# A change to a kernel

A Trainium2 kernel in raw Bass. Each change is traced through the code before it is run; then its result is given, and at the end why.

## The inputs

From the reference program:

~~~python
kernel_name = 'mk_seq_preln_d1_jaxref_r4_56402a'
_drawn_inputs = setup_inputs
def setup_inputs(seed: int=0):
    np.random.seed(seed)
    _w = jnp.asarray
    def _L0_attn_setup():
        import jax, jax.numpy as jnp
        import numpy as np
        EMBED_DIM = 512
        NUM_HEADS = 32
        HEAD_DIM = EMBED_DIM // NUM_HEADS
        BATCH = 2
        SEQ_LEN = 512
        key = jax.random.key(seed)
        ks = jax.random.split(key, 5)
        scale = 1.0 / np.sqrt(EMBED_DIM)
        x = jax.random.normal(ks[0], (BATCH, SEQ_LEN, EMBED_DIM), dtype=jnp.float32)
        Wq = jax.random.normal(ks[1], (EMBED_DIM, EMBED_DIM), dtype=jnp.float32) * scale
        Wk = jax.random.normal(ks[2], (EMBED_DIM, EMBED_DIM), dtype=jnp.float32) * scale
        Wv = jax.random.normal(ks[3], (EMBED_DIM, EMBED_DIM), dtype=jnp.float32) * scale
        Wo = jax.random.normal(ks[4], (EMBED_DIM, EMBED_DIM), dtype=jnp.float32) * scale
        return {'x': x, 'Wq': Wq, 'Wk': Wk, 'Wv': Wv, 'Wo': Wo}
    _L0_attn_in = _L0_attn_setup()
    def _L0_ffn_setup():
        import jax, jax.numpy as jnp
        import numpy as np
        HIDDEN = 512
        INTER = 1376
        LUT_SIZE = 16
        def _ghost_linear(x, idx, lut):
            w = lut[idx]
            return jnp.einsum('bsh,oh->bso', x, w)
        key = jax.random.key(seed)
        k_x, k_lut, k_g, k_u, k_d = jax.random.split(key, 5)
        x = jax.random.normal(k_x, (2, 1024, HIDDEN), dtype=jnp.float32)
        lut = jax.random.normal(k_lut, (LUT_SIZE,), dtype=jnp.float32) * 0.02
        gate_idx = jax.random.randint(k_g, (INTER, HIDDEN), 0, LUT_SIZE, dtype=jnp.int32)
        up_idx = jax.random.randint(k_u, (INTER, HIDDEN), 0, LUT_SIZE, dtype=jnp.int32)
        down_idx = jax.random.randint(k_d, (HIDDEN, INTER), 0, LUT_SIZE, dtype=jnp.int32)
        return {'x': x, 'lut': lut, 'gate_idx': gate_idx, 'up_idx': up_idx, 'down_idx': down_idx}
    _L0_ffn_in = _L0_ffn_setup()
    _d = {'L0_attn_x': _L0_attn_in['x'], 'L0_attn_Wq': _L0_attn_in['Wq'], 'L0_attn_Wk': _L0_attn_in['Wk'], 'L0_attn_Wv': _L0_attn_in['Wv'], 'L0_attn_Wo': _L0_attn_in['Wo'], 'L0_ffn_lut': _L0_ffn_in['lut'], 'L0_ffn_gate_idx': _L0_ffn_in['gate_idx'], 'L0_ffn_up_idx': _L0_ffn_in['up_idx'], 'L0_ffn_down_idx': _L0_ffn_in['down_idx']}
    _x0 = _d['L0_attn_x']
    _d['L0_attn_x'] = jax.random.normal(jax.random.fold_in(jax.random.key(seed), 1), (2, 2048, 512), dtype=_x0.dtype)
    del _x0
    return _d
def setup_inputs(seed=0):
    import zlib
    import numpy as np
    out = dict(_drawn_inputs(seed))
    spreads = {}
    factors = {}
    for name, (base, spread) in spreads.items():
        noise = np.random.default_rng([zlib.crc32(name.encode()), seed]).standard_normal(out[name].shape)
        drawn = base * np.exp(spread * noise) if base else spread * noise
        out[name] = jnp.asarray(drawn.astype(out[name].dtype))
    for name, factor in factors.items():
        out[name] = (out[name] * factor).astype(out[name].dtype)
    return out
~~~

## The kernel

This version passes the check below. Parts that the changes do not touch are left out, as marked.

~~~python
from contextlib import ExitStack
import concourse.bass as bass
from concourse import mybir
from concourse.alu_op_type import AluOpType as ALU
ACT = mybir.ActivationFunctionType
AX_X = mybir.AxisListType.X
F32 = mybir.dt.float32
F32R = mybir.dt.float32r
BF16 = mybir.dt.bfloat16
I16 = mybir.dt.int16
I32 = mybir.dt.int32
U8 = mybir.dt.uint8
P = 128
# ... lines 14 to 17 left out
def preln_attention_ghost_ffn(nc, x_in, wq_in, wk_in, wv_in, wo_in, lut_in, gate_in, up_in, down_in, out):
    B, S, D = x_in.shape
    I = gate_in.shape[0]
    LUT = lut_in.shape[0]
    K = D // P
    T = 4
    BT = T * P
    NG = B * S // BT
    GB = S // BT
    C = -(-I // P)
    HALF = LUT // 2
    HIGH_BIT = 3
    SCALE = 1.0 / float((D // 32) ** 0.5)
    def rows(c):
# ... lines 32 to 37 stand in the diff
    xb_dram = x_in.rearrange("b s d -> (b s) d").rearrange("(n p t) d -> n p t d", p=P, t=T)
    ob_dram = out.rearrange("b s d -> (b s) d").rearrange("(n p t) d -> n p t d", p=P, t=T)
    ctx = ExitStack()
    with ctx:
        base = 16512
        def at(name, kib, shape, dt):
            return nc.alloc_sbuf_tensor_at(name, shape, dt, offset=base + int(kib * KIB))
        def sem(name):
            return ctx.enter_context(nc.semaphore(name))
# ... lines 47 to 62 left out
        mat_x = [(at(f"mat_x_hi{b}", 60 + 32 * b, [P, K, D], F32R), at(f"mat_x_lo{b}", 68 + 32 * b, [P, K, D], F32R)) for b in range(B)]
# ... lines 64 to 67 left out
        full = [at(f"full{i}", 180 + 2 * i, [P, D], F32) for i in range(2)]
        xg = [at(f"xg{i}", kib, [P, T, D], F32) for i, kib in enumerate((76, 84, 156))]
        xg_hi = [at(f"xg_hi{i}", 108 + 4 * i, [P, D], F32R) for i in range(4)]
        xg_lo = [at(f"xg_lo{i}", 110 + 4 * i, [P, D], F32R) for i in range(4)]
        xg_n = [at(f"xg_n{i}", 164 + 2 * i, [P, D], F32) for i in range(4)]
# ... lines 73 to 76 left out
        part = [at(f"part{i}", kib, [P, D], F32) for i, kib in enumerate((192, 194, 196, 198, 205.75))]
        high_bit = [at(f"high_bit{i}", 203 + i / 2, [P, D], U8) for i in range(2)]
# ... lines 79 to 82 left out
        lut = at("lut", 204.75, [P, LUT], F32)
        lut_step = at("lut_step", 204.8125, [P, HALF], F32)
# ... lines 85 to 88 left out
        rstd = [at(f"rstd{i}", 205.1875 + i / 16, [P, T], F32) for i in range(2)]
        shift = [at(f"shift{i}", 205.3125 + i / 16, [P, T], F32) for i in range(2)]
        smax = at("smax", 205.4375, [P, 2 * K], F32)
        sbias = at("sbias", 205.5, [P, 2 * K], F32)
        ssum = at("ssum", 205.5625, [P, 2 * K], F32)
        srec = at("srec", 205.625, [P, 2 * K], F32)
        bank = [ctx.enter_context(nc.psum_tensor(f"bank{i}", [P, D], F32)) for i in range(8)]
        idx_dram = nc.dram_tensor("idx_scratch", (U, P, D), U8).ap()
# ... lines 97 to 100 left out
        idx_loaded = [sem(f"idx_loaded{i}") for i in range(8)]
        idx_cast = sem("idx_cast")
        idx_turned = sem("idx_turned")
        idx_laid = sem("idx_laid")
        idx_stored = [sem(f"idx_stored{i}") for i in range(4)]
        idx_back = [sem(f"idx_back{i}") for i in range(3)]
# ... lines 107 to 112 stand in the diff
        mirror_taken = sem("mirror_taken")
        picked_done = sem("picked_done")
        w_hi_done = sem("w_hi_done")
        w_lo_done = sem("w_lo_done")
        xg_loaded = [sem(f"xg_loaded{i}") for i in range(3)]
        xg_stats = sem("xg_stats")
        xg_normed = sem("xg_normed")
        xg_hi_done = sem("xg_hi_done")
        xg_lo_done = sem("xg_lo_done")
        xg_used = sem("xg_used")
        raw_loaded = [sem(f"raw_loaded{i}") for i in range(2)]
# ... lines 124 to 137 stand in the diff
        out_stored = [sem(f"out_stored{i}") for i in range(2)]
        ln1_stats = sem("ln1_stats")
        ln1_done = sem("ln1_done")
        xt_turned = sem("xt_turned")
        xt_hi_done = sem("xt_hi_done")
        xt_lo_done = sem("xt_lo_done")
# ... lines 144 to 158 left out
        GRAM, PROD, SCORE, TURN_V, MIX, FOLD = "gram", "prod", "score", "turn_v", "mix", "fold"
        groups = [(GRAM, 0), (GRAM, 1), (PROD, 0), (PROD, 1), (SCORE, 0), (SCORE, 1),
                  (TURN_V, 0), (MIX, 0), (MIX, 1), (FOLD, 0), (FOLD, 1)]
        number = {g: q for q, g in enumerate(groups)}
        LAST_ITEM = K * len(groups)
# ... lines 164 to 166 left out
        def product_bank(n):
            return bank[4 * (n // K % 2) + n % K]
        def result_of(n):
            (name, b), m = groups[n // K], n % K
            if name == TURN_V:
                return [a[:, :, m * P:(m + 1) * P] for a in wb]
            pair = {GRAM: mat_x[b], SCORE: mat_x[b], PROD: mat_y[b], MIX: mat_y[b],
                    FOLD: (m_hi, m_lo) if b == 0 else wa}[name]
            first = gram_first(m) if name == GRAM else 0
            return [a[:, m, first:] for a in pair]
        def as_result(n, tile):
            name, m = groups[n // K][0], n % K
            if name == TURN_V:
                return tile[:].rearrange("p (k d) -> p k d", k=K)
            return tile[:, gram_first(m):] if name == GRAM else tile[:]
        def gram_first(m):
            return P * min(m, K - 2)
# ... lines 184 to 190 stand in the diff
        M_YZ, M_RX, M_WV, M_RY, M_XZ, M_WX = range(6)
        MERGES = 6
        def merge_count(u, which):
# ... lines 194 to 199 stand in the diff
            for _ in range(min(n, OPS * limit - looked[0])):
                timeline.append(("look", looked[0]))
                looked[0] += 1
                if looked[0] % OPS == 0:
                    timeline.append(("built", looked[0] // OPS - 1))
        def room(n):
            return 15 if n < K * (number[(MIX, 0)] + 1) else 18 if n < K * (number[(FOLD, 0)] + 1) else 24
        idx_per_tile = [1 + (i % 4 == 3) if i < T * GB else (i >= T * GB + 4) + (i == T * NG - 1) for i in range(T * NG)]
        assert sum(idx_per_tile) == U
        MIRROR_AT = T * NG - 4
# ... lines 210 to 220 stand in the diff
                timeline += ([("cast", u + 3)] if u + 3 < U else []) + [("idx", u)]
                u += 1
            timeline.append(("gram", i))
            if T * GB <= i < T * GB + K:
                timeline.append(("take", i - T * GB))
            if 12 <= i < 28 and i % 2 == 0:
                timeline.append(("raw", divmod((i - 12) // 2, K)))
            if i == MIRROR_AT - 1:
# ... lines 229 to 235 stand in the diff
            if n == K * number[(FOLD, 1)]:
                timeline += [("first", "stats1"), ("first", "ln1")]
            timeline.append(("take", n))
            if is_score(n):
                if is_score(n - 1):
                    timeline.append(("norm", n - 1))
                if not is_score(n + 1):
                    timeline.append(("norm", n))
                if n < K * (number[(SCORE, 0)] + 1):
                    timeline.append(("raw", (WO, n % K)))
            if groups[n // K] == (FOLD, 1):
                t = n % K
# ... lines 248 to 254 stand in the diff
        timeline.append(("first", "ln2"))
        look(LOOKS_FIRST[3], U)
        timeline.append(("first", "x2"))
        early = looked[0]
        def late_looks(c):
            if c >= LATE_SLOTS:
                return range(0)
            n = OPS * U - early
            return range(early + n * c // LATE_SLOTS, early + n * (c + 1) // LATE_SLOTS)
        for c in range(1, C):
            assert late_looks(c - 1).stop >= 3 * OPS * (c + 1) or c > LATE_SLOTS or early >= 3 * OPS * (c + 1)
        def built_by(k):
            return [k // OPS] if k % OPS == OPS - 1 else []
        def idx_bank(u):
            return bank[(4 if u < U_HIGH_BANKS else 0) + u % 4][:].bitcast(BF16)
        class Block:
            def __init__(self, j, off):
# ... lines 272 to 275 left out
                self.last = fixed and self.n == NG - 1
                self.parity = off % 2
                self.half = j + off // 2
# ... lines 279 to 285 left out
            def turn_bank(self, t):
                return bank[(6, 4)[self.xt(t)]]
        LN1_STATS, LN1, TURN, LN2 = 1, 2, 3, 8
        FIRST_STATS = 9
        def preparation(b, c):
            if b.last:
                return []
            if b.first:
                return {FIRST_STATS: ["stats1"], C - 1: ["ln1", ("turn", 0), ("turn", 1), "down", ("attend", 0), ("turn", 2),
                        ("attend", 1), ("turn", 3), ("attend", 2), "last down", ("attend", 3), "stats2", "ln2"]}.get(c, [])
# ... lines 296 to 299 left out
            return steps.get(c, [])
        def every_block(eng, run):
            with eng.Fori(0, (NG - 2) // 2) as j:
                run(Block(j, 1))
                run(Block(j, 2))
            run(Block(0, NG - 1))
        blk = ctx.enter_context(nc.Block())
        @blk.sync
        def _(sp):
# ... lines 309 to 323 left out
            def load_raw(w, k):
                r = K * w + k
                if r >= K * WV + 2:
                    sp.wait_ge(product_done, K * number[(TURN_V, 0)] + r - K * WV - 1)
# ... lines 328 to 330 left out
            def load_gram(g):
                if g >= 3:
                    sp.wait_ge(xg_normed, T * (g - 2))
                sp.dma_start(xg[g % 3][:], xb_dram[g]).then_inc(xg_loaded[g % 3], 16)
# ... lines 335 to 341 left out
            for stage, arg in timeline:
                if stage == "idx":
                    if arg + 8 < U:
# ... lines 345 to 347 left out
                if stage == "gram" and arg % T == 2 and arg // T + 3 < NG:
                    load_gram(arg // T + 3)
                if stage == "raw":
                    if arg == (WO, 0):
                        store_idx(U - 1)
# ... lines 353 to 364 left out
            def reload_x(b):
                sp.wait_ge(out_stored[b.parity], 16 * b.half)
                load_x(b)
            def load_m(b):
                sp.wait_ge(attn_done, T * b.n)
                for i, half in enumerate((m_hi, m_lo)):
                    sp.dma_start(flat(half), m_dram[b.half // (GB // 2), i]).then_inc(m_loaded, 16)
            sp.wait_ge(product_done, K * (number[(MIX, 1)] + 1))
            load_x(Block(0, 0))
            for b, pair in enumerate(((m_hi, m_lo), wa)):
                sp.wait_ge(product_lo, K * (number[(FOLD, b)] + 1))
                for i in range(2):
                    sp.dma_start(m_dram[b, i], flat(pair[i])).then_inc(m_stored, 16)
            sp.wait_ge(w_lo_done, U)
# ... lines 379 to 382 left out
            with sp.Fori(0, (NG - 4) // 2) as j:
# ... lines 384 to 388 left out
            load_m(Block(0, NG - 2))
            store(Block(0, NG - 3))
            reload_x(Block(0, NG - 1))
            store(Block(0, NG - 2))
            store(Block(0, NG - 1))
            for i in range(2):
                sp.wait_ge(out_stored[i], 16 * (NG // 2))
        @blk.gpsimd
        def _(pool):
            pool.dma_start(lut[:], lut_in.rearrange("(a n) -> a n", a=1).to_broadcast([P, LUT])).then_inc(lut_loaded, 16)
# ... lines 399 to 403 left out
            for one in (ident, ident_bf):
                pool.affine_select(out=one[:], in_=one[:], compare_op=ALU.not_equal, fill=1.0, base=0,
                                   pattern=[[-1, P]], channel_multiplier=1).then_inc(const_made, 1)
            def low(out_, whole, high):
                return pool.tensor_tensor(out_, whole, high.bitcast(F32), ALU.subtract)
            def weight_low(u):
# ... lines 410 to 416 stand in the diff
                    low(xg_lo[i % 4][:], xg_n[i % 4][:], xg_hi[i % 4][:]).then_inc(xg_lo_done, 1)
                if stage == "raw":
                    w, k = arg
                    r = K * w + k
# ... lines 421 to 431 stand in the diff
                for c in range(C):
                    n = rows(c)
                    pool.wait_ge(h_hi_done, b.count(C, c))
# ... lines 435 to 440 stand in the diff
            every_block(pool, ffn)
        @blk.scalar
        def _(act):
# ... lines 444 to 472 stand in the diff
                if u + 3 < U:
                    fetch_idx(u + 3)
                if u == 15:
                    act.wait_ge(product_done, K * (number[(MIX, 0)] + 1))
                if u == 18:
                    act.wait_ge(product_done, K * (number[(FOLD, 0)] + 1))
                if u == 24:
                    act.wait_ge(product_done, LAST_ITEM)
                if u == 30:
                    act.wait_ge(m_stored, 16 * 2 * B)
                act.copy(w_hi[c][:, kind, :], picked[u % 2][:]).then_inc(w_hi_done, 1)
            def turn_first(step):
                b = Block(0, 0)
                if step == "ln1":
                    for i in range(4):
                        act.wait_ge(idx_stored[i], 16 * ((U - 1 - i) // 4 + 1))
                    normalise(b, xn_first, 0)
# ... lines 490 to 496 stand in the diff
            def normalise(b, into, second):
                stats, done = ((ln1_stats, ln1_done), (ln2_stats, ln2_done))[second]
                act.wait_ge(stats, b.count(1, 0))
                for t in range(T):
                    act.activation(into[:, t, :], x1[b.parity][:, t, :], ACT.Identity, bias=shift[second][:, t:t + 1],
                                   scale=rstd[second][:, t:t + 1]).then_inc(done, 1)
            def x_high(b, t):
# ... lines 504 to 506 left out
                elif b.first and t == 0:
                    act.wait_ge(product_done, K * (number[(TURN_V, 0)] + 1))
                else:
                    act.wait_ge(attn_done, b.count(T, t - (2 if b.between and t else 1)))
                act.copy(xt_hi[b.xt(t)][:].rearrange("p k s -> p (k s)"), b.turn_bank(t)[:]).then_inc(xt_hi_done, 1)
            def x2_high(b):
                if b.first:
                    act.wait_ge(m_stored, 16 * 2 * B)
                for k in range(K):
                    act.wait_ge(x2_turned, b.count(K, k))
                    act.copy(x2t_hi[:, k, :], bank[6 + k % 2][:]).then_inc(x2_hi_done, 1)
            for stage, arg in timeline:
                if stage == "idx":
# ... lines 520 to 527 left out
                    dst = idx_out[u % 4][:].rearrange("p (k i) -> p k i", k=K)
                    if kind < 2:
                        src, dst = src[:, :, 0:n], dst[:, :, 0:n]
                    else:
                        src, dst = src[0:n], dst[0:n]
                    act.copy(dst, src).then_inc(idx_laid, 1)
                    if 4 <= u < 7:
# ... lines 535 to 546 stand in the diff
                    act.copy(xg_hi[i % 4][:], xg_n[i % 4][:]).then_inc(xg_hi_done, 1)
                if stage == "raw":
                    w, k = arg
                    r = K * w + k
                    act.wait_ge(raw_loaded[r % 2], 16 * (r // 2 + 1))
                    if w == WO:
                        act.wait_ge(product_done, K * (number[(PROD, 1)] + 1))
                    act.copy(split_into[w][0][:, k, :], raw[r % 2][:]).then_inc(raw_hi_done, 1)
                if stage == "take":
# ... lines 556 to 587 stand in the diff
                    make_leaves(arg)
                if stage == "built":
                    weight_high(arg)
                if stage == "first":
                    turn_first(arg)
            def ffn(b):
                for c in range(C):
                    n = rows(c)
# ... lines 596 to 598 left out
                    act.activation(h_gate[0:n, :], bank[4][0:n, :], ACT.Silu).then_inc(silu_done, 1)
# ... lines 600 to 606 left out
                    act.copy(h_hi[c % 2][0:n, :], h_full[0:n, :]).then_inc(h_hi_done, 1)
                    if b.first:
                        for k in late_looks(c):
                            make_leaves(k)
                            for u in built_by(k):
                                weight_high(u)
                    for step in preparation(b, c):
                        if step == "ln1":
                            act.wait_ge(x2_turned, b.count(K, K - 1))
                            normalise(b.next(), xn, 0)
                        elif step == "ln2":
                            act.wait_ge(xt_turned, b.next().count(T, T - 1))
                            normalise(b.next(), xn, 1)
                        elif step[0] == "turn":
                            x_high(b.next(), step[1])
# ... lines 622 to 626 left out
        def _(pe):
            def products(out_, terms):
                last = None
                for i, ((lh, ll), (rh, rl)) in enumerate(terms):
                    for j, (a, b) in enumerate(((lh, rh), (ll, rh), (lh, rl))):
                        last = pe.matmul(out_, a, b, start=(i == 0 and j == 0), stop=(i == len(terms) - 1 and j == 2))
                return last
# ... lines 634 to 640 stand in the diff
                    pe.wait_ge(silu_done, C)
                else:
                    pe.wait_ge(xt_lo_done, b.count(T, t - (2 if b.between else 1)))
                for k in range(K):
                    last = pe.transpose(b.turn_bank(t)[:, k * P:(k + 1) * P], source[:, t, k * P:(k + 1) * P], ident[:])
                last.then_inc(xt_turned, 1)
            def attend(b, t):
                pe.wait_ge(xt_lo_done, b.count(T, t))
                if b.first and t == 0:
                    pe.wait_ge(product_lo, K * (number[(FOLD, 0)] + 1))
                if t:
                    pe.wait_ge(x1_done, b.count(T, t - 1))
                if not (isinstance(b.n, int) and b.n < 2):
                    pe.wait_ge(m_loaded, 32 * b.half)
                hi, lo = xt_hi[b.xt(t)], xt_lo[b.xt(t)]
                products(bank[7][:], [((hi[:, k, :], lo[:, k, :]), (m_hi[:, k, :], m_lo[:, k, :]))
                                      for k in range(K)]).then_inc(attn_done, 1)
            def turn_x2(b, source, k):
# ... lines 659 to 662 left out
                for t in range(T):
                    last = pe.transpose(bank[6 + k % 2][:, t * P:(t + 1) * P], source[:, t, k * P:(k + 1) * P], ident[:])
                last.then_inc(x2_turned, 1)
            operands = {PROD: (mat_x, wa), SCORE: (wb, mat_y), MIX: (mat_x, wa), FOLD: (wb, mat_y)}
            before = {PROD: GRAM, SCORE: PROD, MIX: SCORE, FOLD: MIX}
            weight = {PROD: WK, SCORE: WQ, MIX: WO}
            pe.wait_ge(const_made, 4)
            for stage, arg in timeline:
                if stage == "idx":
                    u, c, kind = arg, arg // 3, arg % 3
                    n = rows(c)
                    pe.wait_ge(idx_cast, u + 1)
# ... lines 675 to 683 stand in the diff
                            last = pe.transpose(turned[:, k * P:k * P + n], idx_bf[u % 4][0:n, k * P:(k + 1) * P], ident_bf[0:n, 0:n])
                        else:
                            last = pe.transpose(turned[0:n, k * P:(k + 1) * P], idx_bf[u % 4][:, k * P:k * P + n], ident_bf[:])
                    last.then_inc(idx_turned, 1)
                if stage == "gram":
                    i, batch = arg, arg // (T * GB)
                    if i == T * GB:
                        pe.wait_ge(idx_laid, U_HIGH_BANKS)
                    pe.wait_ge(xg_lo_done, i + 1)
                    start, stop = i % (T * GB) == 0, i % (T * GB) == T * GB - 1
                    hi, lo = xg_hi[i % 4], xg_lo[i % 4]
                    for m in range(K):
                        rows_of, cols = slice(m * P, (m + 1) * P), slice(gram_first(m), D)
                        for j, (a, b) in enumerate(((hi, hi), (lo, hi), (hi, lo))):
                            last = pe.matmul(bank[4 * batch + m][:, cols], a[:, rows_of], b[:, cols],
                                             start=start and j == 0, stop=stop and j == 2)
                        if stop:
                            last.then_inc(product_done, 1)
                    if not stop:
                        last.then_inc(xg_used, 1)
                    elif i + 4 < T * NG:
                        pe.wait_ge(product_done, K * (batch + 1))
                        pe.sem_inc(xg_used, 1)
# ... lines 707 to 713 stand in the diff
                    for i, half in enumerate(mat_x[b]):
                        source = half[:].bitcast(F32)
                        for j, (row, col) in enumerate(pairs):
                            pe.transpose(bank[4 * b + i][:, j * P:(j + 1) * P], source[:, row, col * P:(col + 1) * P], ident[:])
                        last = pe.transpose(bank[4 * b + 2][:, i * P:(i + 1) * P], source[:, 0, P:2 * P], ident[:])
                    last.then_inc(mirrored, 1)
                if stage == "product":
# ... lines 721 to 730 stand in the diff
                        for k in range(K):
                            last = pe.transpose(product_bank(n)[:, k * P:(k + 1) * P], raw[r % 2][:, k * P:(k + 1) * P], ident[:])
                        last.then_inc(product_done, 1)
                        continue
                    left, right = operands[name]
                    left = left[b] if name in (PROD, MIX) else left
                    right = right if name in (PROD, MIX) else right[b]
                    pe.wait_ge(product_lo, K * (number[(before[name], b)] + 1))
                    if name in weight:
                        pe.wait_ge(raw_lo_done, K * (weight[name] + 1))
                    else:
                        pe.wait_ge(product_lo, K * (number[(TURN_V, 0)] + 1))
                    products(product_bank(n)[:], [([a[:, k, m * P:(m + 1) * P] for a in left], [a[:, k, :] for a in right])
                                                  for k in range(K)]).then_inc(product_done, 1)
                if stage == "first":
# ... lines 746 to 752 left out
            def ffn(b):
                def down(c):
                    n = rows(c)
                    pe.wait_ge(h_lo_done, b.count(C, c))
                    if c == 0 and not b.first:
                        pe.wait_ge(y_added, b.count(T, -1))
# ... lines 759 to 765 stand in the diff
                        w = w_hi[c][0:n, 2, :], w_lo[c][0:n, 2, :]
                        for j, (a, x) in enumerate(((hi, w[0]), (lo, w[0]), (hi, w[1]))):
                            last = pe.matmul(bank[t][:], a, x, start=(c == 0 and j == 0), stop=(c == C - 1 and j == 2))
                    last.then_inc(down_done, 1)
                for c in range(C):
                    n = rows(c)
                    if c == 0:
                        pe.wait_ge(x2_lo_done, b.count(K, K - 1))
                    for kind, done, read in ((0, gate_done, silu_done), (1, up_done, h_done)):
# ... lines 775 to 778 left out
                        products(bank[4 + kind][0:n, :],
                                 [([w[c][:, kind, k * P:k * P + n] for w in (w_hi, w_lo)], (x2t_hi[:, k, :], x2t_lo[:, k, :]))
                                  for k in range(K)]).then_inc(done, 1)
                    for step in preparation(b, c):
                        if step[0] == "turn":
                            turn_x(b.next(), xn, step[1])
                        elif step[0] == "attend":
                            attend(b.next(), step[1])
                        elif step == "down":
                            down(c - 1)
                        elif step == "last down":
# ... lines 790 to 803 left out
        def _(dve):
            class Steps:
                base, n = 0, 0
            def step(ins):
# ... lines 808 to 812 left out
            def norm_stats(x, which, done):
                for t in range(T):
                    last = dve.bn_stats(bn[:, t, :], x[:, t, :])
                need(step(last))
# ... lines 817 to 819 left out
                need(step(last))
                need(step(dve.tensor_scalar(var[:], mv[:, :, 1], EPS, None, ALU.add)))
                y = rstd[which]
                need(step(dve.tensor_scalar(y[:].bitcast(I32), var[:].bitcast(I32), -0.5, RSQRT_SEED, ALU.mult, ALU.add)))
                for _ in range(NEWTON):
                    need(step(dve.tensor_tensor(tmp[:], y[:], y[:], ALU.mult)))
                    need(step(dve.scalar_tensor_tensor(out=tmp[:], in0=tmp[:], scalar=-0.5, in1=var[:], op0=ALU.mult, op1=ALU.mult)))
                    need(step(dve.scalar_tensor_tensor(out=y[:], in0=tmp[:], scalar=1.5, in1=y[:], op0=ALU.add, op1=ALU.mult)))
                dve.scalar_tensor_tensor(out=shift[which][:], in0=mv[:, :, 0], scalar=-1.0, in1=y[:], op0=ALU.mult,
                                         op1=ALU.mult).then_inc(done, 1)
# ... lines 830 to 834 left out
            def find_bit(u, bit):
                return step(dve.tensor_scalar(bit_mask[bit][:].bitcast(I16), idx_in[u % 3][:].bitcast(I16), pairs_of(1 << bit),
                                              None, ALU.bitwise_and))
            def find_high(u):
                dve.wait_ge(idx_back[u % 3], 16 * (u // 3 + 1))
                if u >= 2:
                    dve.wait_ge(leaf_made, leaf_count(u - 2, 6))
                dve.tensor_scalar(high_bit[u % 2][:].bitcast(I16), idx_in[u % 3][:].bitcast(I16), HIGH_BIT, pairs_of(1),
                                  ALU.logical_shift_right, ALU.bitwise_and).then_inc(high_made, 1)
            def leaf_0(u):
                dve.wait_ge(high_made, u + 1)
                if u >= 2:
                    dve.wait_ge(w_lo_done, u - 1)
                return step(dve.tensor_scalar(picked[u % 2][:], high_bit[u % 2][:], lut_step[:, 0:1], lut[:, 0:1],
                                              ALU.mult, ALU.add))
            def look_up():
                x, y, z, w, v = part
# ... lines 852 to 855 left out
                for u in range(U):
                    r, more = picked[u % 2], u + 1 < U
                    need(ready)
                    dve.wait_ge(leaf_made, leaf_count(u, 3))
                    merge(0, y, z).then_inc(merged, 1)
                    yield
# ... lines 862 to 868 stand in the diff
                    merge(1, r, y).then_inc(merged, 1)
                    yield
                    dve.wait_ge(leaf_made, leaf_count(u, 6))
                    merge(0, x, z).then_inc(merged, 1)
                    yield
                    if more:
                        find_high(u + 1)
                    yield
                    dve.wait_ge(merged, merge_count(u, M_XZ))
                    merge(1, w, x).then_inc(merged, 1)
# ... lines 879 to 885 left out
                    dve.wait_ge(merged, merge_count(u, M_WX))
                    merge(2, r, w).then_inc(picked_done, 1)
# ... lines 888 to 891 left out
                    if more:
                        dve.wait_ge(picked_done, u + 1)
                        ready = find_bit(u + 1, 2)
                    yield
            def x_low(b, t):
                dve.wait_ge(xt_hi_done, b.count(T, t))
                hi, lo = (a[b.xt(t)][:].rearrange("p k s -> p (k s)") for a in (xt_hi, xt_lo))
                dve.tensor_tensor(lo, b.turn_bank(t)[:], hi.bitcast(F32), ALU.subtract).then_inc(xt_lo_done, 1)
            def add_attention(b, t):
                dve.wait_ge(attn_done, b.count(T, t))
                dve.wait_ge(ln1_done, b.count(T, t))
                dve.tensor_tensor(x1[b.parity][:, t, :], bank[7][:], x1[b.parity][:, t, :], ALU.add).then_inc(x1_done, 1)
            def x2_low(b):
                for k in range(K):
                    dve.wait_ge(x2_hi_done, b.count(K, k))
                    dve.tensor_tensor(x2t_lo[:, k, :], bank[6 + k % 2][:], x2t_hi[:, k, :].bitcast(F32),
                                      ALU.subtract).then_inc(x2_lo_done, 1)
            def stats1(b):
                dve.wait_ge(x_loaded[b.parity], 16 * (b.half + 1))
# ... lines 911 to 921 left out
            dve.tensor_tensor(lut_step[:], lut[:, HALF:LUT], lut[:, 0:HALF], ALU.subtract).then_inc(step_made, 1)
            dve.wait_ge(step_made, 1)
            for stage, arg in timeline:
                if stage == "cast":
# ... lines 926 to 933 left out
                    else:
                        src, dst = (a.rearrange("p (k i) -> p k i", k=K)[:, :, 0:n] for a in (src, dst))
                    dve.tensor_copy(dst, src).then_inc(idx_cast, 1)
                if stage == "stats":
                    g = arg
                    dve.wait_ge(xg_loaded[g % 3], 16 * (g // 3 + 1))
# ... lines 940 to 953 stand in the diff
                    if arg == "stats1":
                        dve.wait_ge(xg_normed, T * NG)
                        stats1(first)
                    elif arg == "stats2":
                        stats2(first)
                    elif arg == "x2":
# ... lines 960 to 964 left out
            def ffn(b):
                for c in range(C):
# ... lines 967 to 971 left out
                    dve.tensor_tensor(h_full[0:n, :], bank[5][0:n, :], h_gate[0:n, :], ALU.mult).then_inc(h_done, 1)
# ... lines 973 to 987 left out
                for t in range(T):
                    dve.tensor_tensor(x1[b.parity][:, t, :], bank[t][:], x1[b.parity][:, t, :], ALU.add).then_inc(y_added, 1)
            ffn(first)
            begun, pairs = Steps.n, (NG - 2) // 2
# ... lines 992 to 997 left out
            ffn(Block(0, NG - 1))
# ... lines 999 to 1001 left out
def kernel(**inputs):
# ... lines 1003 to 1008 left out
    for name, arg in zip(_INS, _ARGS):
# ... lines 1010 to 1017 left out
~~~

## The check

Each version is built for the chip and then run in the instruction-level simulator with its race detector on. The run must end, and the outputs must be finite and agree with the reference within bounds. A version can fail by a data race, a semaphore race, a deadlock, NaN or inf, wrong values, a read of memory that it has not written, or a refusal by the build. The simulator fills memory that was never written with NaN and refuses most reads of bytes that still belong to an earlier tile. The race detector takes semaphore waits and drains, with what follows from them, as order. Queue order serves between TensorE's matmuls and transposes, except in the row-tile case below; on another engine it does not order a compute instruction's write after an earlier compute instruction's read, whatever the distance. It also counts as data races, when nothing orders them, two engines on one PSUM bank and 32-partition quadrant, reads included; two matmuls from different row tiles of one tiling mode into one bank and quadrant; and two Pool instructions in which different Q7 cores both read or both write the same 16 partitions, the cores being counted from each operand's start partition. A wait on an engine's compute instruction covers its earlier compute instructions. Most reads of SBUF or PSUM bytes last written under another tensor's name are refused, padding included.

## Change 1, to the kernel above

~~~diff
--- before.py
+++ after.py
@@ -32,6 +32,7 @@
         return min(P, I - c * P)
     U = 3 * C
     LOOKS_GRAM, LOOKS_CHAIN = 3, 4
+    LOOKS_TAKE, MIRROR_ITEM = 1, 2
     LATE_SLOTS = 8
     LOOKS_FIRST = 8, 8, 8, 8
     assert (D, K, C, NG, GB, LUT) == (512, 4, 11, 8, 4, 16)
@@ -107,6 +108,7 @@
         step_made = sem("step_made")
         high_made = sem("high_made")
         leaf_made = sem("leaf_made")
+        pool_leaf_made = sem("pool_leaf_made")
         merged = sem("merged")
         idx_cleared = sem("idx_cleared")
         mirrored = sem("mirrored")
@@ -124,14 +126,12 @@
         raw_hi_done = sem("raw_hi_done")
         raw_lo_done = sem("raw_lo_done")
         product_done = sem("product_done")
-        product_taken = sem("product_taken")
         product_hi = sem("product_hi")
         product_lo = sem("product_lo")
         smax_done = sem("smax_done")
         sbias_done = sem("sbias_done")
         sexp_done = sem("sexp_done")
         srec_done = sem("srec_done")
-        snorm_done = sem("snorm_done")
         m_stored = sem("m_stored")
         m_loaded = sem("m_loaded")
         x_loaded = [sem(f"x_loaded{i}") for i in range(2)]
@@ -184,7 +184,8 @@
         def is_score(n):
             return groups[n // K][0] == SCORE
         OPS = 12
-        LEAVES = [2, 3, 1, 5, 4, 7, 6]
+        LEAVES = [2, 3, 1, 7, 6]
+        POOL_LEAVES = [5, 4]
         LEAVES_NEXT = {5: [2, 3], 6: [1, 5], 9: [4]}
         LEAVES_SAME = {0: [7], 1: [6]}
         tile_of_leaf = {1: 0, 2: 1, 3: 2, 4: 3, 5: 4, 6: 0, 7: 2}
@@ -194,6 +195,22 @@
             return MERGES * u + which + 1
         def leaf_count(u, j):
             return len(LEAVES) * u + LEAVES.index(j) + 1
+        def pool_leaf_count(u, j):
+            return len(POOL_LEAVES) * u + POOL_LEAVES.index(j) + 1
+        def leaves_after(k, mine):
+            u, p = divmod(k, OPS)
+            start = [(0, j) for j in LEAVES[0:3] + POOL_LEAVES] if k == 0 else []
+            both = start + [(u, j) for j in LEAVES_SAME.get(p, [])] + [(u + 1, j) for j in LEAVES_NEXT.get(p, [])]
+            return [(v, j) for v, j in both if j in mine and v < U]
+        def make_leaf(eng, u, j):
+            eng.wait_ge(high_made, u + 1)
+            if u and j in (1, 2, 3, 5):
+                eng.wait_ge(merged, merge_count(u - 1, {1: M_WX, 2: M_RY, 3: M_XZ, 5: M_WV}[j]))
+            if u and j == 4:
+                eng.wait_ge(picked_done, u)
+            if j in (6, 7):
+                eng.wait_ge(merged, merge_count(u, {6: M_RX, 7: M_YZ}[j]))
+            return part[tile_of_leaf[j]][:], high_bit[u % 2][:], lut_step[:, j:j + 1], lut[:, j:j + 1]
         timeline = []
         looked = [0]
         def look(n, limit):
@@ -210,11 +227,14 @@
         U_HIGH_BANKS = sum(idx_per_tile[0:T * GB])
         U_BEFORE_MIRROR = sum(idx_per_tile[0:MIRROR_AT])
         AHEAD = 2
-        timeline += [("cast", u) for u in range(3)] + [("stats", 0)] + [("gram_in", i) for i in range(AHEAD)]
+        timeline += [("cast", u) for u in range(3)] + [("stats", 0)] + [("gram_n", i) for i in range(AHEAD + 1)]
+        timeline += [("gram_in", i) for i in range(AHEAD)]
         u = 0
         for i in range(T * NG):
             if i % T == 0 and i // T + 1 < NG:
                 timeline.append(("stats", i // T + 1))
+            if i + AHEAD + 1 < T * NG:
+                timeline.append(("gram_n", i + AHEAD + 1))
             if i + AHEAD < T * NG:
                 timeline.append(("gram_in", i + AHEAD))
             for _ in range(idx_per_tile[i]):
@@ -229,7 +249,7 @@
                 timeline.append(("mirror", 0))
             look(LOOKS_GRAM if i >= 8 else 0, 15)
         for n in range(K, LAST_ITEM):
-            if n == K * number[(PROD, 1)]:
+            if n == K * number[(PROD, 0)] + MIRROR_ITEM:
                 timeline.append(("mirror", 1))
             if n >= 2 * K:
                 timeline.append(("product", n))
@@ -248,7 +268,7 @@
                 timeline += ([("first", ("attend", t - 1))] if t else []) + [("first", ("turn", t))]
                 look(LOOKS_FIRST[0], room(n))
             else:
-                look(LOOKS_CHAIN, room(n))
+                look(LOOKS_TAKE if n < 2 * K else LOOKS_CHAIN, room(n))
         look(LOOKS_FIRST[1], room(n))
         timeline += [("first", ("attend", T - 1)), ("first", "stats2")]
         look(LOOKS_FIRST[2], U)
@@ -410,7 +430,23 @@
                 c, kind = u // 3, u % 3
                 pool.wait_ge(w_hi_done, u + 1)
                 low(w_lo[c][:, kind, :], picked[u % 2][:], w_hi[c][:, kind, :]).then_inc(w_lo_done, 1)
+            def make_leaves(k):
+                if k == 0:
+                    pool.wait_ge(step_made, 1)
+                for u, j in leaves_after(k, POOL_LEAVES):
+                    tile, high, step, entry = make_leaf(pool, u, j)
+                    pool.tensor_scalar(tile, high, step, entry, ALU.mult, ALU.add).then_inc(pool_leaf_made, 1)
+            def normalise(i):
+                g, t = i // T, i % T
+                pool.wait_ge(xg_stats, g + 1)
+                if i >= 4:
+                    pool.wait_ge(xg_lo_done, i - 3)
+                    pool.wait_ge(xg_hi_done, i - 3)
+                pool.tensor_scalar(xg_n[i % 4][:], xg[g % 3][:, t, :], rstd[g % 2][:, t:t + 1], shift[g % 2][:, t:t + 1],
+                                   ALU.mult, ALU.add).then_inc(xg_normed, 1)
             for stage, arg in timeline:
+                if stage == "gram_n":
+                    normalise(arg)
                 if stage == "gram_in":
                     i = arg
                     pool.wait_ge(xg_hi_done, i + 1)
@@ -421,11 +457,8 @@
                     pool.wait_ge(raw_hi_done, r + 1)
                     hi, lo = split_into[w]
                     low(lo[:, k, :], raw[r % 2][:], hi[:, k, :]).then_inc(raw_lo_done, 1)
-                if (stage == "take" and not is_score(arg)) or stage == "norm":
-                    hi, lo = result_of(arg)
-                    pool.wait_ge(product_hi, arg + 1)
-                    pool.wait_ge(product_taken, arg + 1)
-                    low(lo, as_result(arg, full[arg % 2]), hi).then_inc(product_lo, 1)
+                if stage == "look":
+                    make_leaves(arg)
                 if stage == "built":
                     weight_low(arg)
             def ffn(b):
@@ -435,6 +468,7 @@
                     low(h_lo[c % 2][0:n, :], h_full[0:n, :], h_hi[c % 2][0:n, :]).then_inc(h_lo_done, 1)
                     if b.first:
                         for k in late_looks(c):
+                            make_leaves(k)
                             for u in built_by(k):
                                 weight_low(u)
             ffn(Block(0, 0))
@@ -444,29 +478,12 @@
             def fetch_idx(u):
                 act.wait_ge(idx_stored[u % 4], 16 * (u // 4 + 1))
                 act.dma_start(idx_in[u % 3][:], idx_dram[u]).then_inc(idx_back[u % 3], 16)
-            def make_leaf(u, j):
-                if u >= U:
-                    return
-                tile = part[tile_of_leaf[j]]
-                act.wait_ge(high_made, u + 1)
-                if u and j in (1, 2, 3, 5):
-                    act.wait_ge(merged, merge_count(u - 1, {1: M_WX, 2: M_RY, 3: M_XZ, 5: M_WV}[j]))
-                if u and j == 4:
-                    act.wait_ge(picked_done, u)
-                if j in (6, 7):
-                    act.wait_ge(merged, merge_count(u, {6: M_RX, 7: M_YZ}[j]))
-                act.activation(tile[:], high_bit[u % 2][:], ACT.Identity, bias=lut[:, j:j + 1],
-                               scale=lut_step[:, j:j + 1]).then_inc(leaf_made, 1)
             def make_leaves(k):
-                u, p = divmod(k, OPS)
                 if k == 0:
                     act.wait_ge(step_made, 1)
-                    for j in LEAVES[0:5]:
-                        make_leaf(0, j)
-                for j in LEAVES_SAME.get(p, []):
-                    make_leaf(u, j)
-                for j in LEAVES_NEXT.get(p, []):
-                    make_leaf(u + 1, j)
+                for u, j in leaves_after(k, LEAVES):
+                    tile, high, step, entry = make_leaf(act, u, j)
+                    act.activation(tile, high, ACT.Identity, bias=entry, scale=step).then_inc(leaf_made, 1)
             def weight_high(u):
                 c, kind = u // 3, u % 3
                 act.wait_ge(picked_done, u + 1)
@@ -490,7 +507,6 @@
                 elif step == "ln2":
                     normalise(b, xn_first, 1)
                 elif step == "x2":
-                    act.wait_ge(product_lo, LAST_ITEM)
                     x2_high(b)
                 elif step[0] == "turn":
                     x_high(b, step[1])
@@ -535,12 +551,6 @@
                         fetch_idx(u - 4)
                 if stage == "gram_in":
                     i = arg
-                    g, t = i // T, i % T
-                    act.wait_ge(xg_stats, g + 1)
-                    if i >= 4:
-                        act.wait_ge(xg_lo_done, i - 3)
-                    act.activation(xg_n[i % 4][:], xg[g % 3][:, t, :], ACT.Identity, bias=shift[g % 2][:, t:t + 1],
-                                   scale=rstd[g % 2][:, t:t + 1]).then_inc(xg_normed, 1)
                     act.wait_ge(xg_normed, i + 1)
                     if i >= 4:
                         act.wait_ge(xg_used, i - 3)
@@ -556,32 +566,26 @@
                     n = arg
                     hi, _ = result_of(n)
                     act.wait_ge(product_done, n + 1)
-                    if n >= 2:
+                    if is_score(n):
                         act.wait_ge(product_lo, n - 1)
-                    if is_score(n):
                         s = n - K * number[(SCORE, 0)]
                         act.wait_ge(smax_done, s + 1)
                         act.mul(sbias[:, s:s + 1], smax[:, s:s + 1], -SCALE).then_inc(sbias_done, 1)
                         act.wait_ge(sbias_done, s + 1)
                         act.activation(full[n % 2][:], product_bank(n)[:], ACT.Exp, bias=sbias[:, s:s + 1], scale=SCALE,
-                                       accum_out=ssum[:, s:s + 1]).then_inc(product_taken, 1)
+                                       accum_out=ssum[:, s:s + 1]).then_inc(sexp_done, 1)
                     else:
                         if n == K * number[(FOLD, 1)]:
                             act.wait_ge(product_done, K * (number[(MIX, 1)] + 1))
                         act.copy(hi, as_result(n, product_bank(n))).then_inc(product_hi, 1)
-                        act.copy(as_result(n, full[n % 2]), as_result(n, product_bank(n))).then_inc(product_taken, 1)
                 if stage == "norm":
                     n, s = arg, arg - K * number[(SCORE, 0)]
                     act.wait_ge(srec_done, s + 1)
-                    act.activation(full[n % 2][:], full[n % 2][:], ACT.Copy, scale=srec[:, s:s + 1]).then_inc(snorm_done, 1)
-                    act.wait_ge(snorm_done, s + 1)
-                    act.copy(result_of(n)[0], full[n % 2][:]).then_inc(product_hi, 1)
+                    act.activation(result_of(n)[0], full[n % 2][:], ACT.Copy, scale=srec[:, s:s + 1]).then_inc(product_hi, 1)
                 if stage == "mirror":
-                    hi, lo = mat_x[arg]
-                    turned = bank[4 * arg:4 * arg + 3]
+                    (hi, lo), turned = mat_x[arg], bank[4 * arg:4 * arg + 3]
                     act.wait_ge(mirrored, arg + 1)
-                    for whole, half in zip(turned, (hi, lo)):
-                        act.copy(half[:, 2:K, 0:2 * P], whole[:].rearrange("p (k d) -> p k d", k=2))
+                    act.copy(hi[:, 2:K, 0:2 * P], turned[0][:].rearrange("p (k d) -> p k d", k=2))
                     act.copy(hi[:, 1, 0:P], turned[2][:, 0:P])
                     act.copy(lo[:, 1, 0:P], turned[2][:, P:2 * P]).then_inc(mirror_taken, 1)
                 if stage == "look":
@@ -634,7 +638,7 @@
             def turn_x(b, source, t):
                 pe.wait_ge(ln1_done, b.count(T, t))
                 if b.first and t == 0:
-                    pe.wait_ge(product_taken, K * (number[(FOLD, 0)] + 1))
+                    pe.wait_ge(product_lo, K * (number[(FOLD, 0)] + 1))
                 elif t == 0:
                     pe.wait_ge(x2_lo_done, b.count(K, -1))
                 elif b.between and t == 1:
@@ -675,9 +679,9 @@
                     if u >= 4:
                         pe.wait_ge(idx_laid, u - 3)
                     if u == U_HIGH_BANKS:
-                        pe.wait_ge(product_taken, K)
+                        pe.wait_ge(product_lo, K)
                     if u == U_BEFORE_MIRROR:
-                        pe.wait_ge(mirror_taken, 1)
+                        pe.wait_ge(mirror_taken, 2)
                     turned = idx_bank(u)
                     for k in range(K):
                         if kind < 2:
@@ -707,7 +711,6 @@
                 if stage == "mirror":
                     b = arg
                     pe.wait_ge(product_lo, K * (b + 1))
-                    pe.wait_ge(product_taken, K * (b + 1))
                     if b == 0:
                         pe.wait_ge(idx_laid, U_BEFORE_MIRROR)
                     pairs = [(0, 2), (1, 2), (0, 3), (1, 3)]
@@ -721,10 +724,10 @@
                     n = arg
                     (name, b), m = groups[n // K], n % K
                     if name == PROD and m == 0:
-                        pe.wait_ge(mirror_taken, b + 1)
+                        pe.wait_ge(mirror_taken, 2 * (b + 1))
                         if b == 0:
                             pe.wait_ge(idx_laid, U)
-                    pe.wait_ge(product_taken, n - 2 * K + 1)
+                    pe.wait_ge(product_lo, n - 2 * K + 1)
                     if name == TURN_V:
                         r = K * WV + m
                         pe.wait_ge(raw_loaded[r % 2], 16 * (r // 2 + 1))
@@ -759,7 +762,7 @@
                     if b.first:
                         pe.wait_ge(w_lo_done, 3 * c + 3)
                         if c == 0:
-                            pe.wait_ge(product_taken, LAST_ITEM)
+                            pe.wait_ge(product_lo, LAST_ITEM)
                     for t in range(T):
                         tokens = slice(t * P, (t + 1) * P)
                         hi, lo = h_hi[c % 2][0:n, tokens], h_lo[c % 2][0:n, tokens]
@@ -862,7 +865,7 @@
                     dve.wait_ge(leaf_made, leaf_count(u, 1))
                     merge(0, r, x).then_inc(merged, 1)
                     yield
-                    dve.wait_ge(leaf_made, leaf_count(u, 4))
+                    dve.wait_ge(pool_leaf_made, pool_leaf_count(u, 4))
                     merge(0, w, v).then_inc(merged, 1)
                     yield
                     dve.wait_ge(merged, merge_count(u, M_RX))
@@ -940,14 +943,27 @@
                     if g >= 2:
                         dve.wait_ge(xg_normed, T * (g - 1))
                     norm_stats(xg[g % 3], g % 2, xg_stats)
+                if stage == "take" and not is_score(arg):
+                    hi, lo = result_of(arg)
+                    dve.wait_ge(product_hi, arg + 1)
+                    dve.tensor_tensor(lo, as_result(arg, product_bank(arg)), hi.bitcast(F32), ALU.subtract).then_inc(product_lo, 1)
+                if stage == "mirror":
+                    lo, turned = mat_x[arg][1], bank[4 * arg:4 * arg + 3]
+                    dve.wait_ge(mirrored, arg + 1)
+                    dve.tensor_copy(lo[:, 2:K, 0:2 * P], turned[1][:].rearrange("p (k d) -> p k d", k=2)).then_inc(mirror_taken, 1)
                 if stage == "take" and is_score(arg):
                     s = arg - K * number[(SCORE, 0)]
                     dve.wait_ge(product_done, arg + 1)
                     dve.reduce_max(smax[:, s:s + 1], product_bank(arg)[:], AX_X).then_inc(smax_done, 1)
                 if stage == "norm":
                     s = arg - K * number[(SCORE, 0)]
-                    dve.wait_ge(product_taken, arg + 1)
+                    dve.wait_ge(sexp_done, s + 1)
                     dve.reciprocal(srec[:, s:s + 1], ssum[:, s:s + 1]).then_inc(srec_done, 1)
+                    hi, lo = result_of(arg)
+                    dve.wait_ge(srec_done, s + 1)
+                    dve.wait_ge(product_hi, arg + 1)
+                    dve.scalar_tensor_tensor(out=lo, in0=full[arg % 2][:], scalar=srec[:, s:s + 1], in1=hi.bitcast(F32),
+                                             op0=ALU.mult, op1=ALU.subtract).then_inc(product_lo, 1)
                 if stage == "look":
                     next(looks)
                 if stage == "first":
~~~

### Trace

1. Hunks, in order.
- Constants `LOOKS_TAKE, MIRROR_ITEM = 1, 2`.
- Semaphores: `pool_leaf_made` added; `product_taken` and `snorm_done` removed.
- Leaves: 5 and 4 go to Pool, so tiles `part[4]` and `part[3]`. New helpers `leaves_after` and `make_leaf`.
- Timeline: a `gram_n` stage runs three tiles ahead. Mirror 1 moves to n=10. Looks for n=4..7 drop from 4 to 1.
- Pool: gains `normalise` (xg_n) and `make_leaves`, also in late looks; loses the product lows.
- Act: loses the norm, the `full` copy and the lo mirror; `norm` now writes hi directly.
- PE: every `product_taken` wait becomes `product_lo`; mirror thresholds are doubled.
- DVE: gains the product lows read from PSUM, one mirror copy and the score low.

2. Look budget. Gram gives 24*3=72. n=4..7 gives 4, and n=8..31 gives 96, so 172, below 15*12=180. n=32..39 brings 204, below 216. n=40..43 brings 236, and three more eights make early=260. Late looks number 396-260=136, 17 per slot. The assert needs 260+17c >= 36c+36, that is c <= 11, and it holds. Unit 15 is built at look 192, after n=31, so Act's wait on product_done 32 refers to earlier stages. Unit 18 is built at look 228, at n=42, after product 39. No stall arises.

3. Leaf order against the counts. Act at k=0 emits 2,3,1 and then 7 (p=0); p=1 emits 6. Later units emit 2,3 at p=5, 1 at p=6, then 7 and 6. That matches `LEAVES = [2, 3, 1, 7, 6]`. Pool emits 5,4 at k=0, then 5 at p=6 and 4 at p=9, matching `POOL_LEAVES`. The merge of w and v waits on `pool_leaf_count(u, 4)` = 2u+2, which covers both leaves. The other merges wait on leaf 3 (5u+2), 1 (5u+3) and 6 (5u+5), all made by Act.

4. May `find_high` overwrite `high_bit` while Pool still reads it? Besides `idx_back`, it waits only on `leaf_made` for u-2. For find_high(u+1) the old readers belong to unit u-1. DVE itself waited `pool_leaf_made` 2(u-1)+2 before unit u-1's w,v merge, earlier on its own queue. Pool's reads are complete by then. Tile reuse: leaf 5 waits M_WV of the previous unit, the last read of v. Leaf 4 waits picked_done u, the last read of w. The `lut` and `lut_step` reads follow `step_made`.

5. The normalise move. Pool norm(i) writes xg_n[i%4], whose previous readers are Act's hi copy and Pool's low of i-4. It waits both xg_hi_done and xg_lo_done at i-3. Trip i=4 waits 1 on each. At loop i it needs hi of tile i-1, whose gram_in precedes it; Pool's lows are issued to i+1. Last trip: norm 31 at i=28 waits 28 of each. Act dropped its wait on xg_lo_done, yet overwrites xg_hi, which Pool's low of i-4 reads. Act waits `xg_normed` i+1, and that increment follows Pool's wait, so order survives. Pool's low reading Pool's own xg_n goes through xg_normed, Act and xg_hi_done, which crosses the Q7 cores properly.

6. The stats side. rstd[g%2] is rewritten by stats g after xg_normed T*(g-1), meaning all of group g-2 is normalised. norm(4) at i=1 needs stats 1, staged at i=0. The reload of xg[g%3] waits T*(g-2). `stats1` waits T*NG. All of these now count Pool's completions. Operands are SBUF fp32 with two fp32 pointer scalars, and Pool touches no PSUM, as the Trainium skill's page on PSUM demands.

7. Product take, non-score. Act writes hi from the bank; DVE waits product_hi n+1, then subtracts bank minus hi. One input is PSUM and one SBUF, so the rule of at most one PSUM tensor input holds, and the two engines are never in the bank together. PE product n waits product_lo n-7, so item n-8's bank is fully read. TURN_V views are [P,4,128] on both sides. Does the dropped `n >= 2` wait matter? It protected `full`, which these items no longer use. For the result tiles, MIX writes mat_y after its own product_done, and PE's earlier SCORE reads are covered by that. TURN_V over wb and SCORE over mat_x follow the same way; FOLD 1 over wa follows MIX 1.

8. Score. Act Exp writes full[n%2] and increments sexp_done. DVE waits s+1, then makes the reciprocal, and Act waits srec_done: this orders Act's own read of full as well. DVE then waits srec_done and product_hi before reading full, srec and hi. Reuse: take n waits product_lo n-1, so item n-2's low is done. Stage order is take n-1, norm n-2, take n, so no cycle. First: take 16 waits 15. Last: take 23, norm 22, norm 23, then take 24; product_hi and product_lo both increment in item order.

9. Mirror. Could `mirror_taken >= 2` be met by the wrong increments? Act and DVE give one each per mirror. PE issues mirror 1 at n=10, after it has passed both waits for 2 (idx 28, product 8). So only mirror 0's two increments can meet it; 4 at n=12 needs all four. Banks: Act reads turned[0] and turned[2], DVE turned[1], which are separate. Writes: DVE writes lo rows 2..3, columns 0..255; Act writes lo row 1, columns 0..127; these are disjoint, also from gram_first's columns. Mirror 1 uses banks 4,5,6 after product_lo 8, while products 8..11 use banks 0..3. Nothing overlaps.

10. Mirror 0 and the indices. Index counts are 20 for i<16, then one per tile from 20: 28 before tile 28. idx 20 at i=20 waits product_lo 4; takes 0..3 are staged at i=16..19. Mirror 0 at i=27 waits idx_laid 28, all staged. No circular wait.

11. Removed waits. x2_high lost product_lo LAST_ITEM=44, but it waits m_stored 64, and sp issues the last stores after product_lo 44. turn_x waits 40, covering banks 4..7 of FOLD 0. `down` waits 44 for banks 0..3. m_dram stores wait product_lo, which implies product_hi.

12. Late looks. Pool does h_lo for chunk c, then leaves, then weight_low, as Act does after h_hi. A leaf waits only on DVE merges of earlier or equal looks. DVE's late-look lines and some address aliases are left out and cannot be checked; `full` and xg_n have fewer or equally ordered users than before.

13. Weighing. Values stay the same in form: score low is full*srec minus hi, against hi rounded from the same product. The riskiest new access is Act's overwrite of xg_hi without its own xg_lo_done wait, closed by `act.wait_ge(xg_normed, i + 1)` behind Pool's wait. Next is find_high against Pool's leaves, closed by `pool_leaf_made` before the w,v merge. No fault was found; the forecast is a pass, with residual risk in unseen aliases.

Verdict before the run: it passes the check (chance of passing: 85 in 100).

### Result

The version passed the check.

## Why change 1 passed

A near version failed with a data race:

~~~text
PsumBankConflict: PSUM bank conflict (core 0): Activation READ(bank2) and the earlier DVE READ(bank2) both use PSUM bank 2, partitions 0-31, and nothing orders them: the earlier instruction is DVE instruction #268 and engine Activation is only synchronized with DVE instructions through #263.
Prior Instruction I-6453 : DVE TensorCopy out=[dt.float32r@mat_x_lo0_90_set+512:[[2048, 128], [1, 128]]] in=[dt.float32@bank2_set+128:[[512, 128], [1, 128]]]  update:S[mirror_taken]++1
Current Instruction I-1370 : ACT TensorCopy out=[dt.float32r@mat_x_hi0_89_set+512:[[2048, 128], [1, 128]]] in=[dt.float32@bank2_set:[[512, 128], [1, 128]]]  update:S[mirror_taken]++1
~~~

From that version to this one:

~~~diff
--- before.py
+++ after.py
@@ -584,8 +584,9 @@
                     act.activation(result_of(n)[0], full[n % 2][:], ACT.Copy, scale=srec[:, s:s + 1]).then_inc(product_hi, 1)
                 if stage == "mirror":
-                    hi, turned = mat_x[arg][0], bank[4 * arg:4 * arg + 3]
+                    (hi, lo), turned = mat_x[arg], bank[4 * arg:4 * arg + 3]
                     act.wait_ge(mirrored, arg + 1)
                     act.copy(hi[:, 2:K, 0:2 * P], turned[0][:].rearrange("p (k d) -> p k d", k=2))
-                    act.copy(hi[:, 1, 0:P], turned[2][:, 0:P]).then_inc(mirror_taken, 1)
+                    act.copy(hi[:, 1, 0:P], turned[2][:, 0:P])
+                    act.copy(lo[:, 1, 0:P], turned[2][:, P:2 * P]).then_inc(mirror_taken, 1)
                 if stage == "look":
                     make_leaves(arg)
@@ -950,6 +951,5 @@
                     lo, turned = mat_x[arg][1], bank[4 * arg:4 * arg + 3]
                     dve.wait_ge(mirrored, arg + 1)
-                    dve.tensor_copy(lo[:, 2:K, 0:2 * P], turned[1][:].rearrange("p (k d) -> p k d", k=2))
-                    dve.tensor_copy(lo[:, 1, 0:P], turned[2][:, P:2 * P]).then_inc(mirror_taken, 1)
+                    dve.tensor_copy(lo[:, 2:K, 0:2 * P], turned[1][:].rearrange("p (k d) -> p k d", k=2)).then_inc(mirror_taken, 1)
                 if stage == "take" and is_score(arg):
                     s = arg - K * number[(SCORE, 0)]
~~~

The easiest place to break is the mirror, now shared by two engines that both start on `mirrored`. Nothing orders Act against DVE there, so they must never touch the same PSUM bank. In this version Act alone reads `turned[0]` and `turned[2]`, including `act.copy(lo[:, 1, 0:P], turned[2][:, P:2 * P]).then_inc(mirror_taken, 1)`, while DVE reads only `turned[1]`. For mirror 0 these are banks 0 and 2 against bank 1; for mirror 1, banks 4 and 6 against bank 5.

The near version left that lo copy on DVE. The message names the pair: DVE I-6453 reads `bank2_set+128` into `mat_x_lo0`, and Act I-1370 reads `bank2_set` into `mat_x_hi0`. The columns are disjoint, but it is one bank and partitions 0-31, with Act synchronized with DVE only through #263 while the read is #268.

The rule comes from the message and the check. The PSUM skill page agrees: it reports ScalarE read with VectorE read on one bank and quadrant colliding on trn2, disjoint columns included. The near version on a chip: not run.

The later waits stay sound: each mirror gives one increment per engine, and PE waits for 2 or for `2 * (b + 1)`.

The trace in hindsight. The forecast was right. Step 9 decided it: it split the banks between Act and DVE and counted `mirror_taken`, exactly where the near version raced, though step 13 ranked the `xg_hi` overwrite as riskier.

False: step 1, Act "loses ... the lo mirror"; it gives up only lo rows 2 and 3 and still copies row 1, columns 0 to 127, as step 9 says. Also false in step 1: "every `product_taken` wait becomes `product_lo`"; the one in PE's mirror stage is removed, beside a `product_lo` wait for the same count that was already there. False: step 12, "A leaf waits only on DVE merges"; `make_leaf` also waits on `high_made`, which `find_high` raises.

The counts 172, 204, 236, 260, 136 and 17 recount correctly. Step 12 left DVE's late looks and the address aliases open; the pass shows no fault there in the simulator.

To carry over. When a PSUM evacuation is split between Act and DVE behind one shared wait, list the bank and 32-partition quadrant of every read on each side; disjoint columns of one bank are not enough, even for two reads.
